# A change to a kernel

A Trainium2 kernel in raw Bass. Each change is traced through the code before it is run; then its result is given, and at the end why.

## The inputs

From the reference program:

~~~python
kernel_name = 'mk_vit_tower_d4_tok_img768_r4_b3973d'
~~~

The reference program's inputs, by name, type and shape:

~~~text
x: float32 [16, 3, 96, 96]
L0_tok_W: float32 [192, 768]
L0_tok_b: float32 [192]
L0_tok_pos: float32 [1, 36, 192]
L0_attn_W_attn: float32 [192, 576]
L0_attn_b_attn: float32 [576]
L0_attn_W_proj: float32 [192, 192]
L0_attn_b_proj: float32 [192]
L0_ffn_router_w: float32 [192, 8]
L0_ffn_router_b: float32 [8]
L0_ffn_w1: float32 [8, 192, 512]
L0_ffn_w2: float32 [8, 192, 512]
L0_ffn_w3: float32 [8, 512, 192]
L1_attn_qkv_w: float32 [576, 192]
L1_attn_proj_w: float32 [192, 192]
L1_attn_proj_b: float32 [192]
L1_ffn_qkv_w: float32 [192, 2304]
L1_ffn_qkv_b: float32 [2304]
L1_ffn_q_norm_w: float32 [64]
L1_ffn_q_norm_b: float32 [64]
L1_ffn_k_norm_w: float32 [64]
L1_ffn_k_norm_b: float32 [64]
L1_ffn_wg_w: float32 [192, 10]
L1_ffn_wg0_w: float32 [192, 2]
L1_ffn_wg1_w: float32 [192, 2]
L1_ffn_proj_w: float32 [768, 192]
L1_ffn_proj_b: float32 [192]
L2_attn_gamma: float32 [192]
L2_attn_beta: float32 [192]
L2_attn_w_qkv: float32 [192, 2304]
L2_attn_w_out: float32 [768, 192]
L2_attn_b_out: float32 [192]
L2_ffn_w_router: float32 [8, 192]
L2_ffn_expert_bias: float32 [8]
L2_ffn_Wg: float32 [8, 384, 192]
L2_ffn_Wu: float32 [8, 384, 192]
L2_ffn_Wd: float32 [8, 192, 384]
L2_ffn_sg: float32 [384, 192]
L2_ffn_su: float32 [384, 192]
L2_ffn_sd: float32 [192, 384]
L3_attn_Wq: float32 [192, 192]
L3_attn_bq: float32 [192]
L3_attn_Wk: float32 [192, 192]
L3_attn_bk: float32 [192]
L3_attn_Wv: float32 [192, 192]
L3_attn_bv: float32 [192]
L3_attn_Wo: float32 [192, 192]
L3_attn_bo: float32 [192]
L3_ffn_router_w: float32 [16, 192]
L3_ffn_w1: float32 [192, 3072]
L3_ffn_w2: float32 [3072, 192]
~~~

## The kernel

This version passes the check below. Parts that the changes do not touch are left out, as marked.

~~~python
from contextlib import ExitStack
import numpy as np
import concourse.bass as bass
from concourse import mybir
# ... lines 5 to 10 stand in the diff
NC_ = 2
CR = (128, C - 128)
CB = (CR[0], CR[1] + 1)
TP = 96
NG = B * N // TP
TAU = 3
HB = 8
HN = HB * N
NB = N // TAU
TOKF = 768 // 128
VW = 64
# ... lines 22 to 28 left out
        self.fq = heads_of_group * dim
        self.fv = heads_of_group * slot
        self.rows = heads_of_group * stride
        self.tm, self.rope, self.qk_norm = token_major, rope, qk_norm
        self.mask, self.gated, self.double_ln = mask, gated, double_ln
        self.v0 = self.ng * 2 * self.fq
        self.width = self.v0 + self.ng * self.fv
        self.vparts = self.ng * self.fv // 384
        self.vpieces = 4 * self.vparts
        self.units = 2 * self.ng
        self.paired = dim == 16
        self.lag = 2 if qk_norm else 1 if token_major else 0
# ... lines 41 to 44 left out
class Moe:
    def __init__(self, name, slots, chunks, up, act, experts, topk, owner, lag):
        self.name, self.slots, self.chunks, self.up, self.act = name, slots, chunks, up, act
        self.experts, self.topk, self.owner, self.lag = experts, topk, owner, lag
# ... lines 49 to 52 left out
        self.units = slots * self.per
        self.width = chunks * 128 * (2 if up else 1)
    def unit(self, u):
        return u // self.per, u // self.chunks % 2, u % self.chunks
    def expert(self, u):
        s, _, ch = self.unit(u)
# ... lines 59 to 61 left out
    def at(self, i):
# ... lines 63 to 65 left out
        half, slot, ch = n // (2 * self.chunks), n // self.chunks % 2, n % self.chunks
        return self.units - 2 * self.per + slot * self.per + half * self.chunks + ch
    def place(self, u):
        return next(i for i in range(self.units) if self.at(i) == u)
# ... lines 70 to 72 left out
        return sum(self.starts_run(v) for v in range(i + 1)) - 1
    def starts_run(self, i):
        u, before = self.at(i), self.at(i - 1) if i else 0
        return i == 0 or (self.expert(u), self.unit(u)[1]) != (self.expert(before), self.unit(before)[1])
A0 = Attn("l0a", 3, 16, 32, N, True, rope=True, mask="causal")
A1 = Attn("l1f", 2, 64, 64, N, True, qk_norm=True, gated=True)
A2 = Attn("l2a", 2, 64, 64, N, False, double_ln=True)
# ... lines 80 to 82 left out
M2 = Moe("l2f", 9, 3, True, ACT.Silu, 8, 2, [e for e in [8, *range(8)] for _ in range(3)], 17)
# ... lines 84 to 86 left out
A0.then, A1.then, A2.then, A3.then = M0, None, M2, M3
# ... lines 88 to 93 left out
AM0 = {m.name: sum(x.weighted(u) for x in MOES[:i] for u in range(x.units)) for i, m in enumerate(MOES)}
SLOTS = [(m, s) for m in MOES for s in range(m.slots)]
RING = 2
PARTS = 9
# ... lines 98 to 103 stand in the diff
LN0 = [2 * i + 2 * sum(1 for k, a in STAGES[:i] if k == "attn" and a.double_ln) for i in range(len(STAGES))]
TAKEN = [2 * sum(1 for k, _ in STAGES[:i] if k == "attn") for i in range(len(STAGES) + 1)]
YN = [sum(1 for k, _ in STAGES[:i] if k != "moe") for i in range(len(STAGES) + 1)]
XV_N = {"l0a": 0, "l1f": 1, "l2a": 2, "l3a": 3}
CONSTS = ["ident", "posb", "bias0", "mh", "rope", "masks", "bias", "gb", "qn", "ebias", "wr0", "wr1", "wr2", "wr3", "sel"]
# ... lines 109 to 114 stand in the diff
    return MS0[m.name] + s
def slot_before(m, s):
# ... lines 117 to 121 left out
    return sum(SLOTS[i][0].per for i in range(n + 1))
def downs_through(n):
    m, s = SLOTS[n]
    return MU0[m.name] + max(m.place(u) for u in range(s * m.per, (s + 1) * m.per)) + 1
def mixed(m, i):
    return AM0[m.name] + sum(m.weighted(m.at(v)) for v in range(i + 1))
def bass_vit_tower(nc, t, out):
# ... lines 129 to 134 stand in the diff
        PSF = PS[:, :, :].rearrange("p b n -> p (b n)")
        OB = PS[:, 6:8, 0:HN // 2]
        def FB(j, part):
            return PS[:, 4 + 2 * j + part, 0:HN]
        def Y(g):
            return PS[0:TP, (2, 2, 3, 0, 0, 1)[g], (g % TAU % 2) * C:(g % TAU % 2 + 1) * C]
# ... lines 141 to 150 stand in the diff
        mv = sb("mv", [TP, NG, 2])
        var = sb("var", [TP, NG])
# ... lines 153 to 155 left out
        nhalf = sb("nhalf", [128, 16])
# ... lines 157 to 160 left out
        bias = sb("bias", [TP, 6, C])
        gb = sb("gb", [128, 4])
        qn = sb("qn", [128, 4])
        qs = sb("qs", [128, 4])
# ... lines 165 to 171 stand in the diff
        wg = sb("wg", [128, NC_, 3 * C])
        wgp = sb("wgp", [64, 3, C])
        RG = [sb(f"RG{r}", [128, NC_, WG_]) for r in range(RING)]
# ... lines 175 to 182 left out
        rl = sb("rl", [128, 4, 16 * 16])
        rs = sb("rs", [128, 8, 16])
        GP = sb("GP", [128, 2, 6, HB])
        GH = sb("GH", [2 * N, 2, 6, HB])
# ... lines 187 to 193 stand in the diff
        CB2 = sb("CB2", [TP, NG, 32], F32R)
        selr = sb("selr", [128, 24], F32R)
        CT = sb("CT", [128, B * N], F32R)
        with ExitStack() as place:
            def sb1(name, shape, dt=F32):
                return place.enter_context(nc.sbuf_tensor(name, shape, dt))
            QB = [sb1(f"QB{r}", [128, HB, 128]) for r in range(2)]
            KS = [sb1(f"KS{r}", [128, HN]) for r in range(2)]
            VS = sb1("VS", [128, HB, 768])
# ... lines 203 to 212 left out
        def weight(m, e, j):
# ... lines 214 to 218 left out
                flat, e = ACC[:, :, :].rearrange("p g f -> p (g f)"), e - 6
            return flat[:, e * B * N + HN * j:e * B * N + HN * (j + 1)]
# ... lines 221 to 226 stand in the diff
        WH.append(sb("WH1", [128, NC_, WG_], F32R))
        WL.append(sb("WL1", [128, NC_, WG_], F32R))
# ... lines 229 to 234 stand in the diff
            "ln_stats", "ln_rstd", "ln_normed", "ln_turned", "xt0_ready", "xt1_ready", "xv0_ready", "xv1_ready",
            "x_high", "x1_high", "x1_low", "x_split",
# ... lines 237 to 242 stand in the diff
            "comb_made", "ct_ready", "ct_sb", "cb_ready", "cb_sb0", "cb_sb1", "f_sb", "ysum_ready",
            "grid_ready", "grid_sb", "grid_s", "grid_e", "grid_o", "grid_turned", "grid_osb",
            "dve_step", "pool_step",
        )}
        in_att = {n: sem("in_att_" + n) for n in ("l0a", "grid", "l1f", "l2a", "l3a")}
# ... lines 248 to 267 left out
        def turned(j, c, lo, hi):
            return PS[lo:hi, 4 + 2 * j + c, 0:HN]
# ... lines 270 to 283 left out
        def tile(ap2, j, tau, width=TP):
            return ap2[:, HN * j + tau:HN * (j + 1):TAU]
        @block.sync
        def _(sp):
            for k in range(TOKF):
# ... lines 289 to 294 stand in the diff
                sp.dma_start(wp[a.name][:, :, :], t["wp_" + a.name]).then_inc(in_att[a.name], 16)
            def up_weights(m, s):
                w, r, before = m.width, s % RING, slot_before(m, s)
                if before is not None:
                    sp.wait_ge(S["gu_hi"], 2 * (before + 1))
                    sp.wait_ge(S["gu_lo"], 2 * (before + 1))
                sp.dma_start(RG[r][:, 0, 0:w], t["gu_" + m.name][s, 0:128]).then_inc(gu_in[r], 16)
                for half in (0, 64):
                    sp.dma_start(RG[r][half:half + 64, 1, 0:w], t["gu_" + m.name][s, 128:C]).then_inc(gu_in[r], 16)
            def down_weights(m, s):
                r, before = s % RING, slot_before(m, s)
                if before is not None:
                    sp.wait_ge(S["dn_hi"], before + 1)
                    sp.wait_ge(S["dn_lo"], before + 1)
                sp.dma_start(RD[r][:, 0:m.chunks * C], t["wd_" + m.name][s]).then_inc(dn_in[r], 16)
# ... lines 310 to 316 left out
            for c in range(NC_):
                sp.dma_start(wg[0:CB[c], c, :], t[f"wg_{c}"]).then_inc(in_att["grid"], 16)
            sp.dma_start(wgp[:, :, :], t["wgp"]).then_inc(in_att["grid"], 16)
# ... lines 320 to 324 left out
            sp.wait_ge(S["y_ready"], 2)
            qkv(A3)
            proj(A3)
            sp.wait_ge(S["gates_made"], 1)
            for hh in range(2):
                for par in range(2):
                    sp.dma_start(GH[N * hh:N * (hh + 1), par], GP[VW * par:VW * par + N, hh]).then_inc(S["gates_in"], 16)
            sp.wait_ge(S["v_ready"], V0["l2a"])
            sp.wait_ge(S["tm_ready"], TM0["l1f"] + A1.units)
# ... lines 334 to 344 left out
            for j in range(2):
                sp.wait_ge(S["h_out"], j + 1)
                sp.dma_start(out.rearrange("b n f -> (b n) f").rearrange("(j p t) f -> j p (t f)", j=2, t=TAU)[j],
                             H[:, TAU * j:TAU * (j + 1), :].rearrange("p t f -> p (t f)")).then_inc(S["out_written"], 16)
            sp.wait_ge(S["out_written"], 32)
        @block.tensor
# ... lines 351 to 357 stand in the diff
                    for c in range(NC_):
                        x = XN[:, TAU * j + tau, c * 128:c * 128 + CR[c]]
                        last = tr(PS[0:CR[c], 4 + 2 * j + c, tau * TP:(tau + 1) * TP], x, cst[0:TP, 0:TP])
                        if moe and c:
                            last = mm(PS[64:128, 5 + 2 * j, tau * TP:(tau + 1) * TP], x, cst[0:TP, 0:TP],
                                      start=True, stop=True)
# ... lines 364 to 370 stand in the diff
            def router(i, e, stage, j):
                wait_xt(stage, j)
                if j == 0:
                    pe.wait_ge(S["x_split"], 2 * MOES.index(STAGES[stage][1]) + 1)
# ... lines 375 to 380 left out
            def moe(m, stage):
                u0, mi = MU0[m.name], MOES.index(m)
                def hidden(u):
# ... lines 384 to 392 left out
                    for k in ((1, 0) if m.up else (0,)):
                        if m.up and u == 0 and k == 0:
                            pe.wait_ge(S["y_taken"], TAKEN[stage])
# ... lines 396 to 427 left out
                def down(i):
                    u = m.at(i)
                    s, j, ch = m.unit(u)
                    I = u0 + i
# ... lines 432 to 437 left out
                    W, hi, lo = DW[s % RING][:, ch], AH[I % PARTS][:, :], AL[I % PARTS][:, :]
# ... lines 439 to 444 left out
                    mm(FB(j, 1), both, lo, start=False, stop=final).then_inc(S["w3_done"], 1)
# ... lines 446 to 476 left out
            def attention(a, stage):
# ... lines 478 to 486 left out
                def token_major(u):
# ... lines 488 to 493 left out
                    if g == 0:
                        wait_xt(stage, j)
                    for tau in range(TAU):
                        for c in range(NC_):
                            last = mm(PSF[0:TP, 1024 + tau * 2 * a.fq:1024 + (tau + 1) * 2 * a.fq],
                                      tile(XT[0:CB[c], c, 0:B * N], j, tau),
# ... lines 500 to 505 stand in the diff
                    if a.tm:
                        pe.wait_ge(S["tm_done"], TM0[a.name] + u + 1)
# ... lines 508 to 512 left out
                    for k in range(2):
# ... lines 514 to 521 left out
                        elif a.paired:
                            wide = VW if k == 0 else a.fq
                            for r in range(2):
                                for c in range(NC_):
                                    off = (2 * g + k) * a.fq
# ... lines 527 to 532 stand in the diff
                                          TX[u % 2][:, (2 * tau + k) * a.fq:(2 * tau + k + 1) * a.fq],
                                          cst[0:TP, 0:TP])
                        else:
                            for c in range(NC_):
                                off = (2 * g + k) * a.fq
                                last = mm(PS[0:a.fq, k, 0:HN].rearrange("f (b n) -> f b n", b=HB), W[0:CB[c], c, off:off + a.fq],
                                          xv_half(c, j, CB[c]), start=(c == 0), stop=(c == NC_ - 1))
                    last.then_inc(S["qk_ready"], 1)
                def values(j, p):
                    pair, part = 4 * j + p // a.vparts, p % a.vparts
# ... lines 543 to 549 stand in the diff
                    last.then_inc(S["v_ready"], 1)
                def scores(u):
# ... lines 552 to 594 left out
                def output(tiles, groups):
                    for t6 in tiles:
                        for g in groups:
                            last = mm(Y(t6), tile(OT[0:a.fv, g * B * N:(g + 1) * B * N], t6 // TAU, t6 % TAU), P2[:, g, :],
# ... lines 599 to 605 stand in the diff
                for i in range(a.units + lag + 4):
                    if a.tm and i < a.units:
# ... lines 608 to 645 left out
            def grid_attention(stage):
                pe.wait_ge(in_att["grid"], 48)
                for i in range(NG):
# ... lines 649 to 651 left out
                    if ks == 0:
                        wait_xt(stage, j)
# ... lines 654 to 687 left out
            for i, (kind, arg) in enumerate(STAGES):
                if kind == "moe":
                    moe(arg, i)
                elif kind == "attn":
                    attention(arg, i)
                else:
                    grid_attention(i)
# ... lines 695 to 704 stand in the diff
                    xt_copy(copy, 0, j, kind == "grid").then_inc(S["xt0_ready"], 1)
                if kind == "attn":
                    copy(xv_half(0, j, 128).rearrange("k b (m t) -> k t b m", t=TAU),
                         PS[:, 4 + 2 * j, 0:HN].rearrange("k (t b m) -> k t b m", t=TAU, b=HB)).then_inc(S["xv0_ready"], 1)
            def evac_split(k, m, j):
# ... lines 710 to 712 left out
                act.wait_ge(S["ln_turned"], 2 * k + j + 1)
                if j == 0:
                    copy(XT[:, 0, cols], turned(j, 0, 0, 128)).then_inc(S["xt0_ready"], 1)
                copy(XT[0:64, 1, cols], turned(j, 1, 0, 64)).then_inc(S["xt1_ready"], 1)
                if j == 1:
                    act.wait_ge(S["xt0_ready"], XT0_N[k] + 2)
                copy(XH[:, cols], turned(j, 0, 0, 128)).then_inc(S["x_high"], 1)
                copy(X1[:, cols], turned(j, 1, 0, 128)).then_inc(S["x1_high"], 1)
            def up_high(m, s, part):
# ... lines 722 to 726 left out
                activation(WH[r][:, part, 0:m.width], RG[r][:, part, 0:m.width], ACT.Copy).then_inc(S["gu_hi"], 1)
            def down_high(m, s):
# ... lines 729 to 732 left out
                activation(DW[r][:, 0:m.chunks, 0:C], RD[r][:, 0:m.chunks * C].rearrange("p (k f) -> p k f", f=C),
                           ACT.Copy).then_inc(S["dn_hi"], 1)
            def moe(m, k):
                u0, mi = MU0[m.name], MOES.index(m)
                def gate(u):
# ... lines 738 to 743 left out
                    else:
                        if u >= 12 * m.rings:
                            act.wait_ge(S["ah_lo"], u0 + m.place(u - 12 * m.rings) + 1)
                        activation(af(m, u), PS[:, m.bank + u % 2, 0:HN], m.act).then_inc(S["a_ready"], 1)
                def high(i):
# ... lines 749 to 755 left out
                    activation(AH[I % PARTS][:, :], af(m, u), ACT.Copy).then_inc(S["ah_hi"], 1)
                def weights_turned():
                    act.wait_ge(S["ct_ready"], mi + 1)
                    e2 = 2 * m.experts
                    activation(CT[0:e2, :].rearrange("p (j n) -> p j n", j=2), PS[0:e2, 4:7:2, 0:HN],
                               ACT.Copy).then_inc(S["ct_sb"], 1)
                def spread(e):
                    act.wait_ge(S["cb_ready"], 16 * mi + 2 * e + 1)
                    activation(weight(m, e, 0), PS[:, 6, 0:HN], ACT.Copy).then_inc(cb_sb[0], 1)
# ... lines 765 to 788 left out
                for j in range(2):
                    act.wait_ge(S["w3_done"], u0 + m.half_end(j))
                    for part in range(2):
                        activation(summed(m, j, part), FB(j, part), ACT.Copy).then_inc(S["f_sb"], 1)
# ... lines 793 to 795 left out
            def router_squares(i, w):
# ... lines 797 to 801 left out
                activation(x, x, ACT.Square, scale=4.0).then_inc(S["r_square"], 1)
                act.wait_ge(S["r_square"], n + 2)
                activation(x, x, ACT.Square).then_inc(S["r_exp"], 1)
            def router_exp(i, w, rows):
                act.wait_ge(S["r_shift"], i + 1)
                activation(rl[0:rows, 1, 0:w], rl[0:rows, 0, 0:w], ACT.Exp).then_inc(S["r_exp"], 1)
            def attention(a, stage):
                u0 = UNIT0[a.name]
                def keys(u):
# ... lines 811 to 831 left out
                    elif a.qk_norm:
                        activation(o, i, ACT.Identity, bias=qn[:, 3:4], scale=qn[:, 2:3]).then_inc(S["k_sb"], 1)
                    else:
                        activation(o, i, ACT.Copy).then_inc(S["k_sb"], 1)
                def queries(u):
# ... lines 837 to 841 left out
                    for h in range(a.hg):
# ... lines 843 to 845 left out
                        else:
                            rows = VW + a.fq
                            o = QB[u % 2][0:rows, 0:HB // 2, h * N:(h + 1) * N].rearrange("f i (m t) -> f t i m", t=TAU)
                            last = activation(o, PS[0:rows, 0, 0:HN // 2].rearrange("f (t i m) -> f t i m", t=TAU, m=NB), ACT.Copy,
                                              scale=mh[0:rows, h:h + 1])
                    last.then_inc(S["q_sb"], 1)
                def vals(j, p):
                    act.wait_ge(S["v_ready"], V0[a.name] + j * a.vpieces + p + 1)
                    o = 384 * (p % a.vparts)
                    activation(VS[:, 4 * j + p // a.vparts, o:o + 384], PS[:, 4 + 2 * j + p % 2, 0:384],
                               ACT.Copy).then_inc(S["v_sb"], 1)
# ... lines 857 to 861 left out
                def probs_turned(u):
# ... lines 863 to 867 left out
                    activation(view(PT[u % 2][:, :]), view(PS[:, 4, :]), ACT.Copy).then_inc(S["pt_sb"], 1)
                def outs(u):
# ... lines 870 to 873 left out
                    activation(OT[0:a.fv, o:o + HN].rearrange("f (i r n) -> f r i n", i=4, r=2),
                               OB[0:a.fv, :, :].rearrange("f r (i n) -> f r i n", i=4), ACT.Copy).then_inc(S["o_sb"], 1)
                def square(u):
                    n = u + 1
                    act.wait_ge(S["tm_ready"], TM0[a.name] + n)
                    if u >= 1:
                        act.wait_ge(S["tm_sum"], u)
                    activation(T2[:, :], PSF[0:TP, 1024:1024 + TAU * 256], ACT.Square).then_inc(S["tm_square"], 1)
                    act.wait_ge(S["qk_ready"], u0 + u - 1)
                    activation(TX[u % 2][:, :], PSF[0:TP, 1024:1024 + TAU * 256], ACT.Copy).then_inc(S["tm_taken"], 1)
                lag = a.lag
                for i in range(a.units + lag + 4):
                    if a.qk_norm and i < a.units:
                        square(i)
# ... lines 888 to 894 stand in the diff
                    for p in pieces(a, i):
                        vals(1, p)
# ... lines 897 to 901 left out
                        exps(i - lag - 1)
                    if 0 <= i - lag - 3 < a.units:
# ... lines 904 to 909 stand in the diff
                        down_high(a.then, 0)
                    if a is A0 and i == 7:
                        activation(selr[:, :], sel[:, 0:24], ACT.Copy)
# ... lines 913 to 917 left out
            def exponential(j):
                act.wait_ge(S["grid_s"], j + 1)
                e = sg1[:, 1, 0:108]
                activation(e, e, ACT.Exp, scale=0.25).then_inc(S["grid_e"], 1)
            def grid_attention(stage):
                for i in range(0, NG):
# ... lines 924 to 926 left out
                    activation(GQ[:, i * 576:(i + 1) * 576].rearrange("p (n w) -> p n w", n=2),
                               PS[0:TP, 2 * (i % 2):2 * (i % 2) + 2, 0:288], ACT.Copy).then_inc(S["grid_sb"], 1)
                    if i == NG - 2:
                        exponential(0)
                for j in range(2):
                    for g in range(TAU * j, TAU * (j + 1)):
                        act.wait_ge(S["grid_turned"], g + 1)
                        activation(GT[:, 3 * g * TP:3 * (g + 1) * TP], PS[0:64, 4 + g % 2, 0:3 * TP],
                                   ACT.Copy).then_inc(S["grid_osb"], 1)
# ... lines 936 to 940 left out
            for i, (kind, arg) in enumerate(STAGES):
                if kind == "moe":
                    moe(arg, i)
                    continue
# ... lines 945 to 951 stand in the diff
                    continue
                grid_attention(i)
        @block.vector
        def _(dve):
# ... lines 956 to 961 left out
            def statistics(n, src, j):
# ... lines 963 to 969 left out
                V.tensor_scalar(var[:, TAU * j:TAU * (j + 1)], mv[:, TAU * j:TAU * (j + 1), 1], EPS, None,
                                ALU.add).then_inc(S["ln_stats"], 1)
            def normalised(n, src, j):
                dve.wait_ge(S["ln_rstd"], n + 1)
                for g in range(TAU * j, TAU * (j + 1)):
                    last = V.tensor_scalar(XN[:, g, 0:C], src[:, g, 0:C], mv[:, g, 0:1], rstd[:, g:g + 1],
                                           ALU.subtract, ALU.mult)
# ... lines 977 to 989 stand in the diff
                kind, a = STAGES[k]
                double = kind == "attn" and a.double_ln
# ... lines 992 to 1005 left out
            def rotate(a, u):
# ... lines 1007 to 1018 left out
                V.tensor_tensor(TX[u % 2][:, 0:2 * TAU * VW].rearrange("p (n x) -> p n x", x=VW)[:, :, 0:a.fq],
                                T2[:, f2:2 * f2].rearrange("p (n x) -> p n x", x=a.fq),
                                t2.rearrange("p (n x) -> p n x", x=a.fq), ALU.add).then_inc(S["tm_done"], 1)
# ... lines 1022 to 1028 left out
            def second_half_in(k):
                kind, a = STAGES[k]
                if kind != "moe":
                    evac_xt(k, kind, a, 0)
                layer_norm(k, 1)
                if a is A0:
# ... lines 1035 to 1040 stand in the diff
                V.tensor_tensor(WL[r][:, part, 0:m.width], RG[r][:, part, 0:m.width],
                                WH[r][:, part, 0:m.width].bitcast(F32), ALU.subtract).then_inc(S["gu_lo"], 1)
            def down_low(m, s):
# ... lines 1044 to 1047 left out
                V.tensor_tensor(W[:, :, C:256], raw[:, :, 128:C], W[:, :, 128:C].bitcast(F32),
                                ALU.subtract).then_inc(S["dn_lo"], 1)
            def split_x(m, j):
                mi, cols = MOES.index(m), slice(HN * j, HN * (j + 1))
                dve.wait_ge(S["x_high"], 2 * mi + j + 1)
                V.tensor_tensor(XL[:, cols], turned(j, 0, 0, 128), XH[:, cols].bitcast(F32),
                                ALU.subtract).then_inc(S["x_split"], 1)
                dve.wait_ge(S["x1_high"], 2 * mi + j + 1)
                V.tensor_tensor(X1[64:128, cols], turned(j, 1, 64, 128), X1[64:128, cols].bitcast(F32),
                                ALU.subtract).then_inc(S["x1_low"], 1)
# ... lines 1058 to 1136 left out
            def router_scaled(m, view):
# ... lines 1138 to 1142 left out
                V.tensor_tensor(CB2[:, :, e:2 * e], c, CB2[:, :, 0:e].bitcast(F32),
                                ALU.subtract).then_inc(S["comb_made"], 1)
            def centre(n):
                c, g = n // A1.ng, n % A1.ng
                if n == 0:
                    dve.wait_ge(in_att["l1f"], 48)
# ... lines 1149 to 1156 left out
            def moe(m, k):
                u0, mi = MU0[m.name], MOES.index(m)
                def product(u):
                    U = u0 + u
                    dve.wait_ge(S["sg_ready"], SG0[m.name] + u + 1)
                    if u >= 12 * m.rings:
                        dve.wait_ge(S["ah_lo"], u0 + m.place(u - 12 * m.rings) + 1)
                    V.tensor_tensor(af(m, u), SG[u % 2][:, :], PS[:, 2 + u % 2, 0:HN], ALU.mult).then_inc(S["a_ready"], 1)
                def weigh(i):
# ... lines 1166 to 1168 left out
                    V.tensor_tensor(af(m, u), af(m, u), PS[:, m.run(i) % 2, 0:HN], ALU.mult).then_inc(S["am_ready"], 1)
                def low(i):
                    u, I = m.at(i), u0 + i
                    dve.wait_ge(S["ah_hi"], I + 1)
                    V.tensor_tensor(AL[I % PARTS][:, :], af(m, u), AH[I % PARTS][:, :].bitcast(F32),
                                    ALU.subtract).then_inc(S["ah_lo"], 1)
# ... lines 1175 to 1177 left out
                def second_half_split():
                    dve.wait_ge(S["ln_turned"], 2 * k + 2)
                    V.tensor_copy(XT[:, 0, HN:], turned(1, 0, 0, 128)).then_inc(S["xt0_ready"], 1)
                    split_x(m, 1)
                for u in range(m.units + m.lag):
                    if m.up and u < m.units:
# ... lines 1184 to 1189 stand in the diff
                        router_half(m, view)
                    if u == (4 if m is M0 else 5):
# ... lines 1192 to 1216 left out
            def stream(k, j):
                kind, a = STAGES[k - 1] if k else ("patch", None)
# ... lines 1219 to 1226 left out
                elif kind == "moe":
                    dve.wait_ge(S["ysum_ready"], 2 * MOES.index(a) + j + 1)
                    g, pair, third = TAU * j, PS[0:TP, 4 + 2 * j, 0:2 * C], PS[0:TP, 5 + 2 * j, 0:C]
# ... lines 1230 to 1280 left out
            def attention(a, stage):
                u0 = UNIT0[a.name]
                def normalised_heads(u):
# ... lines 1284 to 1286 left out
                    V.tensor_tensor(tx, tx, ssq[:, 2, :].unsqueeze(2).to_broadcast([TP, 12, 64]),
                                    ALU.mult).then_inc(S["tm_done"], 1)
                def mean_square(u):
                    dve.wait_ge(S["tm_square"], u + 1)
                    link(V.tensor_reduce(ssq[:, 0, :], T2[:, :].rearrange("p (h d) -> p h d", d=64), X, ALU.add))
                    V.tensor_scalar(ssq[:, 1, :], ssq[:, 0, :], 1.0 / 64, EPS, ALU.mult, ALU.add).then_inc(S["tm_sum"], 1)
# ... lines 1293 to 1306 left out
                def shift(u):
# ... lines 1308 to 1319 left out
                    V.tensor_tensor(e, s, mx.unsqueeze(2).to_broadcast([a.rows, HB, N]),
                                    ALU.subtract).then_inc(S["s_taken"], 1)
                def norm(u):
# ... lines 1323 to 1328 left out
                    if a.gated:
# ... lines 1330 to 1332 left out
                        pairs = inv.rearrange("p (i r) -> p r i", r=2)
# ... lines 1334 to 1338 left out
                    V.tensor_tensor(PN[u % 2][0:a.rows, :, 0:N], e, inv.unsqueeze(2).to_broadcast([a.rows, HB, N]),
                                    ALU.mult).then_inc(S["p_sb"], 1)
                lag = a.lag
                for i in range(a.units + lag + 4):
# ... lines 1343 to 1357 left out
                        up_low(a.then, 0, i - 5)
                    if a.then and i == 7:
# ... lines 1360 to 1365 stand in the diff
                    dve.wait_ge(S["grid_sb"], 3 * j + 3)
                    prod, q, k = grid_product(j)
                    link(V.tensor_tensor(prod.rearrange("p (q k f) -> p q k f", q=3, k=3), q, k, ALU.mult))
# ... lines 1369 to 1374 left out
                    V.tensor_tensor(e3, s3, mx.unsqueeze(3).to_broadcast([TP, 3, 12, 3]),
                                    ALU.subtract).then_inc(S["grid_s"], 1)
# ... lines 1377 to 1391 left out
                                link(last)
                    last.then_inc(S["grid_o"], 1)
# ... lines 1394 to 1399 stand in the diff
            for i, (kind, arg) in enumerate(STAGES):
                if i == 0 or STAGES[i - 1][0] != "attn":
# ... lines 1402 to 1412 left out
        def _(pool):
# ... lines 1414 to 1433 left out
            for i, (kind, arg) in enumerate(STAGES):
                double, moe = kind == "attn" and arg.double_ln, kind == "moe"
                if arg is A0 or arg is A1:
                    pads(arg)
                for j in range(2):
                    for second in range(2 if double else 1):
                        pool.wait_ge(S["ln_stats"], n + 1)
                        r = rstd[:, TAU * j:TAU * (j + 1)]
                        G.tensor_tensor(r, var[:, TAU * j:TAU * (j + 1)], nhalf[0:TP, 0:TAU], ALU.pow).then_inc(S["ln_rstd"], 1)
# ... lines 1443 to 1447 left out
                if kind != "moe":
                    pool.wait_ge(S["ln_normed"], 2 * i + 2)
                    G.tensor_tensor(H[:, :, :], H[:, :, :], bias[:, 1 + y, :].unsqueeze(1).to_broadcast([TP, NG, C]),
                                    ALU.add).then_inc(S["bias_added"], 1)
                    y += 1
                elif arg.up:
                    mi, u0 = MOES.index(arg), MU0[arg.name]
                    for n_ in range(arg.units):
# ... lines 1456 to 1461 left out
                        G.tensor_tensor(af(arg, u), af(arg, u), weight(arg, e, j), ALU.mult).then_inc(S["am_ready"], 1)
                if kind == "attn" and arg.qk_norm:
                    for u in range(arg.units):
                        pool.wait_ge(S["tm_sum"], u + 1)
                        G.tensor_tensor(ssq[:, 2, :], ssq[:, 1, :], nhalf[0:TP, 0:12], ALU.pow).then_inc(S["tm_rstd"], 1)
def layouts(a):
# ... lines 1468 to 1472 left out
    def chunks(w, b=None):
        o = z(128, NC_, w.shape[1])
        for c in range(NC_):
            o[0:CR[c], c] = w[128 * c:128 * c + CR[c]]
        if b is not None:
            o[CR[1], 1] = b
        return o
    def attn(at, wq, wk, wv, wo, bq, bk, bv):
# ... lines 1481 to 1509 left out
    def moe(m, gate, up, down):
# ... lines 1511 to 1519 left out
    t["wr2"] = chunks(a["L2_ffn_w_router"].T)
    t["wr3"] = chunks(a["L3_ffn_router_w"].T)
    t["bias0"] = np.broadcast_to(a["L0_tok_b"], (TP, C))
# ... lines 1523 to 1529 stand in the diff
    t["ident"] = np.eye(128, dtype=f)
    sel = z(128, 24 + 64)
# ... lines 1532 to 1567 left out
~~~

## The check

Each version is built for the chip and then run in the instruction-level simulator with its race detector on. The run must end, and the outputs must be finite and agree with the reference within bounds. A version can fail by a data race, a semaphore race, a deadlock, NaN or inf, wrong values, a read of memory that it has not written, or a refusal by the build. The simulator fills memory that was never written with NaN and refuses most reads of bytes that still belong to an earlier tile. The race detector takes semaphore waits and drains, with what follows from them, as order. Queue order serves between TensorE's matmuls and transposes, except in the row-tile case below; on another engine it does not order a compute instruction's write after an earlier compute instruction's read, whatever the distance. It also counts as data races, when nothing orders them, two engines on one PSUM bank and 32-partition quadrant, reads included; two matmuls from different row tiles of one tiling mode into one bank and quadrant; and two Pool instructions in which different Q7 cores both read or both write the same 16 partitions, the cores being counted from each operand's start partition. A wait on an engine's compute instruction covers its earlier compute instructions. Most reads of SBUF or PSUM bytes last written under another tensor's name are refused, padding included.

## Change 1, to the kernel above

~~~diff
--- before.py
+++ after.py
@@ -5,6 +5,7 @@
 ALU = mybir.AluOpType
 ACT = mybir.ActivationFunctionType
 F32 = mybir.dt.float32
+F32R = mybir.dt.float32r
 BF16 = mybir.dt.bfloat16
 X = mybir.AxisListType.X
 B, N, C = 16, 36, 192
@@ -98,6 +99,7 @@
 WG_ = 1024
 GRP = 14
 STAGES = [("attn", A0), ("moe", M0), ("grid", None), ("attn", A1), ("attn", A2), ("moe", M2), ("attn", A3), ("moe", M3)]
+XT1_N = [2 * sum(1 for k, a in STAGES[:i] if a is not A2) for i in range(len(STAGES))]
 XT0_N = [2 * sum(1 for k, a in STAGES[:i] if k != "attn" or a.tm) for i in range(len(STAGES))]
 PADDED = [A0, A1, A3]
 ROUTER = {"l0f": (0, 8), "l2f": (2, 8), "l3f": (3, 16)}
@@ -109,6 +111,9 @@
 def pieces(a, i):
     n = 4 if a.tm else 3
     return range(a.vpieces * (i - 1) // n, a.vpieces * i // n) if 1 <= i <= n else ()
+W2 = [(0, 1536, 2304), (1, 1536, 2304), (0, 0, 768), (1, 0, 768), (0, 768, 1536), (1, 768, 1536)]
+def w2_needed(col):
+    return next(2 * (i // 2 + 1) for i, (_, lo, hi) in enumerate(W2) if lo <= col < hi)
 def second_half(stage, a):
     return {A0: 3, A1: 4, A2: 6, A3: 3}[a]
 def slot_index(m, s):
@@ -129,6 +134,9 @@
     with ExitStack() as ctx:
         def sb(name, shape, dt=F32):
             return ctx.enter_context(nc.sbuf_tensor(name, shape, dt))
+        def over(name, shape):
+            with ExitStack() as place:
+                return place.enter_context(nc.sbuf_tensor(name, shape, F32R))
         def sem(name):
             return ctx.enter_context(nc.semaphore(name))
         PS = ctx.enter_context(nc.psum_tensor("PS", [128, 8, 512], F32))
@@ -141,10 +149,12 @@
         H = sb("H", [TP, NG, C])
         XN = sb("XN", [TP, NG, 256])
         XT = sb("XT", [128, NC_, B * N])
+        W2H = over("W2H", [128, NC_, A2.width])
         ACC = sb("ACC", [128, NG, C])
         BIG = sb("BIG", [128, TOKF * B * N])
         OT = sb("OT", [128, 6 * B * N])
         WTOK = OT[:, 0:TOKF * C].rearrange("p (k f) -> p k f", k=TOKF)
+        X2H = over("X2H", [128, NC_, B * VW])
         MIX = sb("MIX", [128, NC_ * B * VW])
         XV = MIX[:, :].rearrange("k (c n) -> k c n", c=NC_)
         st = sb("st", [TP, NG, 6])
@@ -165,7 +175,9 @@
         ebias = sb("ebias", [TP, 8])
         sel = sb("sel", [128, 24 + 64])
         wr = [sb(f"wr{i}", [128, NC_, e]) for i, e in enumerate((8, GRP, 8, 16))]
-        wqkv = {a.name: sb("wqkv_" + a.name, [128, NC_, a.width]) for a in (A0, A1)}
+        wqkv = {"l0a": sb("wqkv_l0a", [128, NC_, A0.width])}
+        W2L = over("W2L", [128, NC_, A2.width])
+        wqkv["l1f"] = sb("wqkv_l1f", [128, NC_, A1.width])
         wp = {a.name: sb("wp_" + a.name, [a.fv, a.ng, C]) for a in (A0, A1, A2)}
         wqkv["l3a"], wp["l3a"] = wqkv["l0a"], wp["l0a"]
         wqkv["l2a"] = wqkv["l1f"]
@@ -187,7 +199,6 @@
         maxp = sb("maxp", [TP, NG])
         top8 = sb("top8", [TP, NG, 8])
         sg1 = sb("sg1", [TP, 3, 216])
-        F32R = mybir.dt.float32r
         WH = [sb("WH0", [128, NC_, WG_], F32R)]
         WL = [sb("WL0", [128, NC_, WG_], F32R)]
         DW = [sb("DW0", [128, 4, 2 * C], F32R)]
@@ -221,6 +232,20 @@
         def picks(m, e):
             c = e if m.experts == 8 else 8 + e
             return selr[:, c:c + 1].to_broadcast([128, 128])
+        def w2_high(c, lo, hi):
+            return W2H[:, c, lo:hi]
+        def w2_low(c, lo, hi):
+            return W2L[:, c, lo:hi]
+        def x2(part, j):
+            x = (X2H[:, 0, :], XVL[:, :], X2H[:, 1, :])[part]
+            return x if j is None else x.rearrange("k (b n) -> k b n", b=B)[:, HB * j:HB * (j + 1), 0:N]
+        def x2_full(c, j):
+            x = XT[:, 0, HN * j:HN * (j + 1)] if c == 0 else rl[:, :, :].rearrange("p k e -> p (k e)")[:, HN * j:HN * (j + 1)]
+            return x.rearrange("k (b n) -> k b n", b=HB)
+        def by_time(x):
+            return x.rearrange("k b (m t) -> k t b m", t=TAU)
+        def turned_by_time(j, c, lo, hi):
+            return turned(j, c, lo, hi).rearrange("k (t b m) -> k t b m", t=TAU, b=HB)
         XH = sb("XH", [128, B * N], F32R)
         XL = sb("XL", [128, B * N], F32R)
         X1 = sb("X1", [128, B * N], F32R)
@@ -229,6 +254,7 @@
         DW.append(sb("DW1", [128, 4, 2 * C], F32R))
         AH = [sb(f"AH{r}", [128, HN], F32R) for r in range(PARTS)]
         AL = [sb(f"AL{r}", [128, HN], F32R) for r in range(PARTS)]
+        XVL = sb("XVL", [128, B * VW], F32R)
         S = {n: sem(n) for n in (
             "in_first", "in_const", "gu_in0", "gu_in1", "dn_in0", "dn_in1", "out_written", "h_out",
             "centred", "patch_summed", "pads",
@@ -237,6 +263,7 @@
             "tm_ready", "tm_square", "tm_taken", "tm_sum", "tm_rstd", "tm_done", "qk_ready", "q_sb", "k_sb", "v_ready", "v_sb",
             "s_ready", "s_taken", "e_ready", "p_sb", "pt_ready", "pt_sb", "o_ready", "o_sb", "y_ready",
             "bias_added", "y_taken", "qk_pads",
+            "w2_hi", "w2_lo", "x2_made", "x2_hi",
             "logits", "gates_made", "gates_in", "r_shift", "r_tanh", "r_half", "r_square", "r_exp",
             "g_ready", "sg_ready", "a_ready", "am_ready", "ah_hi", "ah_lo", "w3_done",
             "gu_hi", "gu_lo", "dn_hi", "dn_lo",
@@ -289,6 +316,11 @@
                 sp.dma_start(WTOK[:, k, :], t["wtok"][:, k, :]).then_inc(in_patch[k], 16)
                 sp.dma_start(BIG[:, k * B * N:(k + 1) * B * N], t["patch"][:, k, :]).then_inc(in_patch[k], 16)
             def qkv(a):
+                if a is A2:
+                    sp.dma_start(wqkv[a.name][:, 0, :], t["wqkv_l2a_0"]).then_inc(in_att[a.name], 16)
+                    for half in (0, 64):
+                        sp.dma_start(wqkv[a.name][half:half + 64, 1, :], t["wqkv_l2a_1"][0:64]).then_inc(in_att[a.name], 16)
+                    return
                 for c in range(NC_):
                     sp.dma_start(wqkv[a.name][0:CB[c], c, :], t[f"wqkv_{a.name}_{c}"]).then_inc(in_att[a.name], 16)
             def proj(a):
@@ -351,7 +383,7 @@
         def _(pe):
             mm, tr = nc.tensor.matmul, nc.tensor.transpose
             def turn(k, j):
-                moe = STAGES[k][0] == "moe"
+                moe = STAGES[k][0] == "moe" or STAGES[k][1] is A2
                 for tau in range(TAU):
                     if tau == 0:
                         pe.wait_ge(S["ln_normed"], 2 * k + j + 1)
@@ -364,7 +396,7 @@
                 last.then_inc(S["ln_turned"], 1)
             def wait_xt(k, j):
                 pe.wait_ge(S["xt0_ready"], XT0_N[k] + j + 1)
-                pe.wait_ge(S["xt1_ready"], 2 * k + j + 1)
+                pe.wait_ge(S["xt1_ready"], XT1_N[k] + j + 1)
             def wait_xv(a, j):
                 pe.wait_ge(S["xv0_ready"], 2 * XV_N[a.name] + j + 1)
                 pe.wait_ge(S["xv1_ready"], 2 * XV_N[a.name] + j + 1)
@@ -500,6 +532,10 @@
                                       W[0:CB[c], c, g * 2 * a.fq:(g + 1) * 2 * a.fq],
                                       start=(c == 0), stop=(c == NC_ - 1))
                     last.then_inc(S["tm_ready"], 1)
+                def split_products(o, pairs):
+                    for n, (w, x) in enumerate(pairs):
+                        last = mm(o, w, x, start=(n == 0), stop=(n == len(pairs) - 1))
+                    return last
                 def qk(u):
                     g, j = a.unit(u)
                     U = u0 + u
@@ -527,6 +563,13 @@
                                     last = mm(PS[VW * r:VW * r + wide, k, 0:HN // 2].rearrange("f (b n) -> f b n", n=N),
                                               W[0:CB[c], c, off:off + wide], xv_half(c, j, CB[c])[:, r:HB:2, :],
                                               start=(c == 0), stop=(c == NC_ - 1))
+                        elif a is A2:
+                            o = (2 * g + k) * a.fq
+                            pe.wait_ge(S["w2_lo"], w2_needed(o))
+                            last = split_products(PS[:, k, 0:HN].rearrange("f (b n) -> f b n", b=HB), [
+                                (w2_high(0, o, o + a.fq), x2(0, j)), (w2_high(0, o, o + a.fq), x2(1, j)),
+                                (w2_low(0, o, o + a.fq), x2(0, j)), (w2_high(1, o, o + a.fq), x2(2, j)),
+                                (w2_low(1, o, o + a.fq), x2(2, j))])
                         elif a.tm:
                             for tau in range(TAU):
                                 last = tr(PS[0:a.fq, k, tau * TP:(tau + 1) * TP],
@@ -543,7 +586,15 @@
                     wait_xv(a, j)
                     if p >= 2:
                         pe.wait_ge(S["v_sb"], V0[a.name] + j * a.vpieces + p - 1)
-                    for c in range(NC_):
+                    if a is A2:
+                        lo, rows = a.v0 + 384 * part, slice(2 * pair * VW, 2 * (pair + 1) * VW)
+                        hi = lo + 384
+                        pe.wait_ge(S["w2_lo"], w2_needed(lo))
+                        last = split_products(PS[:, 4 + 2 * j + p % 2, 0:384], [
+                            (x2(0, None)[:, rows], w2_high(0, lo, hi)), (x2(1, None)[:, rows], w2_high(0, lo, hi)),
+                            (x2(0, None)[:, rows], w2_low(0, lo, hi)), (x2(2, None)[:, rows], w2_high(1, lo, hi)),
+                            (x2(2, None)[:, rows], w2_low(1, lo, hi))])
+                    for c in range(0 if a is A2 else NC_):
                         last = mm(PS[:, 4 + 2 * j + p % 2, 0:384], XV[0:CB[c], c, 2 * pair * VW:2 * (pair + 1) * VW],
                                   W[0:CB[c], c, a.v0 + 384 * part:a.v0 + 384 * (part + 1)],
                                   start=(c == 0), stop=(c == NC_ - 1))
@@ -599,7 +650,7 @@
                                       start=(g == 0 and t6 % TAU != 1), stop=(g == a.ng - 1), skip_group_check=True)
                     return last
                 lag = a.lag
-                pe.wait_ge(in_att[a.name], 48)
+                pe.wait_ge(in_att[a.name], 64 if a is A2 else 48)
                 pe.wait_ge(S["in_const"], 16 * (len(consts) - FIRST))
                 if a.gated:
                     pe.wait_ge(S["centred"], 1)
@@ -695,10 +746,20 @@
         @block.scalar
         def _(act):
             activation = nc.scalar.activation
+            def x2_high(k, j):
+                for c in range(NC_):
+                    act.wait_ge(S["x2_made"], 2 * j + c + 1)
+                    activation(x2(2 * c, j), x2_full(c, j), ACT.Copy).then_inc(S["x2_hi"], 1)
+            def w2_split(n):
+                if n == 0:
+                    gaps = X2H[:, :, :].rearrange("p c (b n) -> p (c b) n", n=VW)[:, :, N:]
+                    activation(gaps, nhalf[:, 0:1].unsqueeze(2).to_broadcast([128, NC_ * B, VW - N]), ACT.Copy, scale=0.0)
+                    act.wait_ge(in_att["l2a"], 64)
+                    act.wait_ge(S["tm_sum"], A1.units)
+                c, lo, hi = W2[n]
+                activation(w2_high(c, lo, hi), wqkv["l2a"][:, c, lo:hi], ACT.Copy).then_inc(S["w2_hi"], 1)
             def evac_xt(k, kind, a, j):
                 def copy(o, i):
-                    if kind == "attn" and a.double_ln:
-                        return activation(o, i, ACT.Identity, bias=gb[:, 2:3], scale=gb[:, 0:1])
                     return activation(o, i, ACT.Copy)
                 act.wait_ge(S["ln_turned"], 2 * k + j + 1)
                 if kind != "attn" or a.tm:
@@ -888,7 +949,10 @@
                     if i == 0:
                         for p in range(a.vpieces):
                             if p == second_half(stage, a):
-                                evac_xt(stage, "attn", a, 1)
+                                if a is A2:
+                                    x2_high(stage, 1)
+                                else:
+                                    evac_xt(stage, "attn", a, 1)
                             vals(0, p)
                             if a.gated and p == 7:
                                 router_exp(1, HB * GRP, 128)
@@ -904,6 +968,9 @@
                         probs_turned(i - lag - 3)
                     if 0 <= i - lag - 4 < a.units:
                         outs(i - lag - 4)
+                    if a is A1 and i >= a.units + lag + 1:
+                        for n in range(2):
+                            w2_split(2 * (i - a.units - lag - 1) + n)
                     if a.then and 4 <= i < 6:
                         up_high(a.then, 0, i - 4)
                     if a.then and i == 6:
@@ -945,7 +1012,10 @@
                 y += 1
                 if arg is A3:
                     clear_pairs()
-                evac_xt(i, kind, arg, 0)
+                if arg is A2:
+                    x2_high(i, 0)
+                else:
+                    evac_xt(i, kind, arg, 0)
                 if kind == "attn":
                     act.wait_ge(S["in_const"], 16 * (len(consts) - FIRST))
                     attention(arg, i)
@@ -977,13 +1047,23 @@
                 return last
             def evac_xt(k, kind, a, j):
                 def copy(o, i):
-                    if kind == "attn" and a.double_ln:
-                        return V.tensor_scalar(o, i, gb[0:64, 1:2], gb[0:64, 3:4], ALU.mult, ALU.add)
                     return V.tensor_copy(o, i)
+                if a is A2:
+                    dve.wait_ge(S["ln_turned"], 2 * k + j + 1)
+                    for c in range(NC_):
+                        V.tensor_scalar(by_time(x2_full(c, j)), turned_by_time(j, c, 0, 128), gb[:, c:c + 1],
+                                        gb[:, 2 + c:3 + c], ALU.mult, ALU.add).then_inc(S["x2_made"], 1)
+                    for c in range(NC_):
+                        dve.wait_ge(S["x2_made"], 2 * j + c + 1)
+                        dve.wait_ge(S["x2_hi"], 2 * j + c + 1)
+                        rows = slice(64 * c, 128)
+                        V.tensor_tensor(x2(1 + c, j)[rows], x2_full(c, j)[rows], x2(2 * c, j)[rows].bitcast(F32),
+                                        ALU.subtract).then_inc(S[f"xv{c}_ready"], 1)
+                    return
                 dve.wait_ge(S["ln_turned"], 2 * k + j + 1)
                 xt_copy(copy, 1, j, kind == "grid").then_inc(S["xt1_ready"], 1)
                 if kind == "attn":
-                    dve.wait_ge(S["xt1_ready"], 2 * k + j + 1)
+                    dve.wait_ge(S["xt1_ready"], XT1_N[k] + j + 1)
                     V.tensor_copy(xv_half(1, j, CB[1]), XT[0:CB[1], 1, HN * j:HN * (j + 1)].rearrange("k (b n) -> k b n", b=HB)
                                   ).then_inc(S["xv1_ready"], 1)
             def layer_norm(k, j, parts=(0, 1, 2)):
@@ -1035,6 +1115,11 @@
                     first_rotation(a)
                 if kind != "moe":
                     evac_xt(k, kind, a, 1)
+            def w2_split(n):
+                dve.wait_ge(S["w2_hi"], n + 1)
+                c, lo, hi = W2[n]
+                V.tensor_tensor(w2_low(c, lo, hi), wqkv["l2a"][:, c, lo:hi], w2_high(c, lo, hi).bitcast(F32),
+                                ALU.subtract).then_inc(S["w2_lo"], 1)
             def up_low(m, s, part):
                 r = s % RING
                 dve.wait_ge(S["gu_hi"], 2 * slot_index(m, s) + part + 1)
@@ -1184,6 +1269,8 @@
                         product(u)
                     if u == 1:
                         second_half_split()
+                    if m is M2 and u == 2:
+                        V.memset(XV[:, 1, :].rearrange("p (b n) -> p b n", n=VW)[:, 2:, N:], 0.0)
                     if u == 3:
                         view = router_shift(m)
                     if u == 4 and m is not M0:
@@ -1360,6 +1447,12 @@
                         down_low(a.then, 0)
                     if 0 <= i - a.first_out - 1 < 3:
                         layer_norm(stage + 1, 0, (i - a.first_out - 1,))
+                    if a is A1 and i >= a.units + lag + 2:
+                        for n in range(2):
+                            w2_split(2 * (i - a.units - lag - 2) + n)
+                    if a is A2 and i == 0:
+                        for n in range(4, 6):
+                            w2_split(n)
             def grid_attention():
                 qkv = GQ.rearrange("p (j k f) -> p j k f", j=2, k=3)
                 for j in range(2):
@@ -1394,6 +1487,7 @@
                     dve.wait_ge(S["grid_o"], j + 1)
             V.memset(CT[:, :].bitcast(F32), 0.0)
             V.memset(CB2[:, :, :].bitcast(F32), 0.0)
+            V.memset(XVL[:, :].bitcast(F32), 0.0)
             V.memset(MIX[:, :], 0.0)
             link(V.memset(XT[64:65, 1, :], 1.0))
             dve.wait_ge(S["in_first"], 16 * FIRST)
@@ -1523,7 +1617,9 @@
     t["bias"] = np.broadcast_to(np.stack([a[n] for n in (
         "L0_attn_b_proj", "L1_attn_proj_b", "L1_ffn_proj_b", "L2_attn_b_out", "L3_attn_bo")]), (TP, 5, C))
     t["posb"] = np.broadcast_to(a["L0_tok_pos"].reshape(1, NB, TAU, C), (HB, NB, TAU, C)).reshape(TP, TAU, C)
-    t["gb"] = np.concatenate([chunks(a[n][:, None])[:, :, 0] for n in ("L2_attn_gamma", "L2_attn_beta")], axis=1)
+    gb = np.concatenate([chunks(a[n][:, None])[:, :, 0] for n in ("L2_attn_gamma", "L2_attn_beta")], axis=1)
+    gb[64:, 1::2] = gb[0:64, 1::2]
+    t["gb"] = gb
     t["qn"] = np.stack([np.concatenate([a["L1_ffn_" + n]] * 2) for n in
                         ("q_norm_w", "q_norm_b", "k_norm_w", "k_norm_b")], axis=1)
     t["ebias"] = np.broadcast_to(a["L2_ffn_expert_bias"], (TP, 8))
~~~

### Trace

1. The diff, hunk by hunk.
- `F32R` moves to module level; new helpers `XT1_N`, `W2`, `w2_needed`.
- `over(name, shape)` allocates an F32R SBUF tensor in a local `ExitStack` and frees it on return.
- `W2H` comes before `ACC`, `X2H` before `MIX`, `W2L` before `wqkv_l1f`; `XVL` is a plain allocation.
- Views `w2_high`, `w2_low`, `x2`, `x2_full` (over `XT` and `rl`); semaphores `w2_hi`, `w2_lo`, `x2_made`, `x2_hi`.
- SP `qkv(A2)`: three DMAs. PE: `turn` duplicates chunk 1 for A2, five-matmul groups in `qk` and `values`, `in_att` wait 64.
- ACT: `x2_high`, `w2_split`. DVE: new `evac_xt` branch, `w2_split`, two memsets.
- Host: `gb` rows 64.. duplicated.

2. Where do the overlays land? A freed tensor's address goes to the next allocation, if the allocator is a stack. `X2H` is 2 × 1024 × 4 = 8192 bytes, the size of `MIX`. A2: `fq` = 128, `fv` = 128, and width 2304 in `W2` gives `ng` = 6, `v0` = 1536, `vparts` = 2, `vpieces` = 8, `units` = 12. `W2H` is 2 × 2304 × 4 = 18432 bytes. It covers `ACC` (6 × 192 × 4 = 4608) and `BIG` (6 × 576 × 4 = 13824) exactly: 4608 + 13824 = 18432. `W2L` is 18432 bytes, placed just before `wqkv_l1f`. A1 has the same head shape, so `W2L` lies on `wqkv_l1f`, which is also `wqkv["l2a"]`. Net growth is `XVL`, 4096 bytes; the total cannot be formed from the printed lines.

3. Does the low split destroy its own input? DVE `w2_split(n)` reads `wqkv["l2a"][:, c, lo:hi]` and writes `w2_low(c, lo, hi)` at the same offsets, element for element in place. ACT has read that range first: `dve.wait_ge(S["w2_hi"], n + 1)`. The six ranges of `W2` are disjoint, so no range is read under the old name after being written as `W2L`. Rows: chunk 0 is loaded on 128 partitions, chunk 1 on 0:64 and 64:128, so all bytes read are written. Four DMAs with `proj` give 64, matched by both waits.

4. Bias row. `CB[1]` = 65 carried a ones row; the new chunk-1 load takes `[0:64]` only. The printed `bias` list names only `L2_attn_b_out` for A2, and the printed inputs hold no qkv bias for it.

5. Counts for `w2_split`. A1 has `lag` 2, `units` 12, so i runs 0..17. ACT: i = 15, 16, 17 give n = 0,1; 2,3; 4,5. DVE: i = 16, 17 give n = 0..3, and A2 at i = 0 gives n = 4, 5. `w2_needed`: column 1536 → 2, column 0 → 4, column 768 → 6. PE's `values` waits for 2, `qk` with g ≤ 2 (o ≤ 640) for 4, g ≥ 3 for 6. All are reachable, each semaphore has one incrementing engine.

6. `XT1_N`. Stages 0..4 give 2k; A2 is stage 4 and no longer increments `xt1_ready`; stage 5 gives 8, stage 6 gives 10, stage 7 gives 12. DVE's A2 branch increments `xv0_ready` and `xv1_ready` once per half each, keeping `2 * XV_N + j + 1`. `xv0_ready` is now incremented by DVE at stage 4 and by ACT elsewhere; each is behind `ln_turned` of its stage, which follows PE's earlier waits on the same semaphore.

7. PSUM sharing. For A2 only DVE reads `turned_by_time(j, c, 0, 128)`, banks 4+2j+c; ACT reads SBUF copies after `x2_made`. PE's `values` writes those banks after `wait_xv`, which covers DVE's reads. Rows 64:128 of chunk 1 are written by the `moe and c` matmul. No collision here.

8. The `gaps` write. ACT in `w2_split(0)`, at i = 15 of A1, writes columns 36:64 of all 32 blocks of `X2H`, before its two waits. These bytes are `XV`, which PE's `values` read whole rows of in A1. ACT's `vals` waited on `v_ready` for every piece by i = 4, so PE's reads are covered. The padding becomes zero under `X2H`; `x2_high` then writes columns 0:36 of both chunks on 128 partitions. PE's reads of `X2H` follow `xv*_ready`, behind `x2_hi`, which covers ACT's earlier `gaps` write. In chunk 1, DVE rewrites rows 64:128 in place after `x2_hi`.

9. ACT writing `W2H` over `ACC` and `BIG` during late A1. The only waits in `w2_split` itself are `in_att["l2a"]` and `tm_sum` ≥ 12. The second suggests `T2` lives in `ACC`: DVE's `mean_square` read it before incrementing `tm_sum`. The definitions at lines 203 to 212 are left out, so other tenants cannot be listed.

10. `rl` as scratch. It holds 1024 floats per partition, 576 are used. The router of A1's gate uses it early in A1; DVE writes it at stage 4 after `ln_turned`. ACT's last access is at A1 p = 7, covered through PE. M2's router rewrites it under the same name.

11. Return of `MIX` for A3. After A2 all 8192 bytes were last written as `X2H`. A3's `values` reads `XV[0:CB[c], c, 2*pair*VW:2*(pair+1)*VW]`, whole 128-column pairs with padding columns 36:64. `evac_xt` rewrites only `xv_half`, which matches `[:, b, 0:N]`. The new memset is `XV[:, 1, :]...[:, 2:, N:]`: chunk 1 only, blocks 2..15 only. That leaves chunk 0's padding and chunk 1's blocks 0 and 1, 18 blocks of 28 columns. Is anything else writing them as `MIX`? `MIX` carries a name suggesting reuse by the MoE stage, and `weight` or `summed` may place data there: two experts' weights are 2 × 576 = 1152 floats = 1024 + 128, exactly chunk 0 plus two blocks of chunk 1. That fits the slice `2:` precisely: flat columns 0:1152 are rewritten in M2 under `MIX`, and the memset covers the rest. The defining lines are left out, but the arithmetic closes the gap.

12. Ones row of chunk 1. A3's DVE copy writes `xv_half(1, j, 65)` from `XT[0:65, 1]`, and `XT[:, 1]` is untouched by the A2 branch, so row 64 keeps 1.0. The memset at M2 u = 2 follows DVE's wait on `ln_turned` 2k+2, covering PE's A2 reads; A3's read follows `xv1_ready`.

13. Products. Chunk 0: hi·hi, hi·lo, lo·hi. Chunk 1: duplicated high weights against [x high; x low], duplicated low weights against the same; the sum is complete. Outputs are 288 and 384 columns, inside one bank. DVE's two SBUF inputs start on the same partition (0 or 64). `XVL` padding is zeroed by a memset through `.bitcast(F32)` under its own name.

14. Weighing. The semaphore counts close, and the overlays match their neighbours to the byte. The riskiest new access is ACT's write of `W2H` over `ACC` and `BIG`, closed by `act.wait_ge(S["tm_sum"], A1.units)` for `T2`; other tenants are in left-out lines. Second is A3's padding read, closed by the memset and step 11. Third is space, 4096 bytes more. No printed line shows a fault, so the forecast is a pass, with a data race the likeliest alternative.

Verdict before the run: it passes the check (chance of passing: 57 in 100).

### Result

The version read memory that it had not written, or went out of bounds.

~~~text
RuntimeError: Attempt to read data for sbuf tensor XVL (id: 101) accessed memory that's potentially conflicting with
  - TX1 (line 210, 
~~~

## Trying a fix

The message refuses a read of XVL and names TX1, with line 210; the rest is cut. In the failing file line 210 is the return of `sb1`, so TX1 lives in `place`. XVL is allocated after that stack closes: XH to AL take 50176 bytes, and XVL then lands on TX1. DVE zeroes XVL once, before the stages. A1's `square(u)` then writes `TX[u % 2]`, so the zeroes are gone. A2's `evac_xt` rewrites only columns 0:36 of each block of 64, yet `values` reads `x2(1, None)[:, rows]` whole. The plain `XVL` allocation with its early memset sets this off. A repair must zero XVL after the last foreign write and keep it off tensors that A2 may use. TX1's neighbours are left out, so `wg`, 4608 bytes and likely idle after the grid, is safer than the tail.

~~~diff
--- before.py
+++ after.py
@@ -182,4 +182,5 @@
         wqkv["l3a"], wp["l3a"] = wqkv["l0a"], wp["l0a"]
         wqkv["l2a"] = wqkv["l1f"]
+        XVL = over("XVL", [128, B * VW])
         wg = sb("wg", [128, NC_, 3 * C])
         wgp = sb("wgp", [64, 3, C])
@@ -255,5 +256,4 @@
         AH = [sb(f"AH{r}", [128, HN], F32R) for r in range(PARTS)]
         AL = [sb(f"AL{r}", [128, HN], F32R) for r in range(PARTS)]
-        XVL = sb("XVL", [128, B * VW], F32R)
         S = {n: sem(n) for n in (
             "in_first", "in_const", "gu_in0", "gu_in1", "dn_in0", "dn_in1", "out_written", "h_out",
@@ -1448,4 +1448,6 @@
                     if 0 <= i - a.first_out - 1 < 3:
                         layer_norm(stage + 1, 0, (i - a.first_out - 1,))
+                    if a is A1 and i == 0:
+                        V.memset(XVL[:, :].bitcast(F32), 0.0)
                     if a is A1 and i >= a.units + lag + 2:
                         for n in range(2):
@@ -1488,5 +1490,4 @@
             V.memset(CT[:, :].bitcast(F32), 0.0)
             V.memset(CB2[:, :, :].bitcast(F32), 0.0)
-            V.memset(XVL[:, :].bitcast(F32), 0.0)
             V.memset(MIX[:, :], 0.0)
             link(V.memset(XT[64:65, 1, :], 1.0))
~~~

XVL's 4096 bytes fit in `wg`, and the tail allocation goes. The memset in A1 follows DVE's wait on that stage's `ln_turned`, which covers the grid's matmuls, and A2's `xv0_ready` covers the memset for PE. No count changes. The risks are a left-out tenant of `wg` in late A1 or A2, and a second fault behind the first, such as another tenant of ACC or BIG, or the padding A3 reads. A pass is somewhat likelier than not. Chance of passing: 62 in 100.

The patched version read memory that it had not written, or went out of bounds.

~~~text
RuntimeError: Attempt to read data for sbuf tensor MIX (id: 14) accessed memory that's potentially conflicting with
  - X2H (line 139, 
~~~

### A second try, on top of the first

The XVL fault is gone; a second one that it hid now shows. A read under the name MIX meets bytes last written as X2H, whose `over` returns at line 139; the rest of the message is cut. In A1 `w2_split(0)` writes columns 36:64 of all 32 blocks of X2H, which are MIX's bytes. A3's `values` reads whole pairs of XV, 128 columns each, in both chunks, while its copies into `xv_half` rewrite only 36 columns of each block. The change's memset at `m is M2 and u == 2` restores chunk 1 from block 2 on: 14 blocks, and does not touch the other 18. Step 11 rested on M2 rewriting flat columns 0:1152; likely that does not hold. A repair must clear both chunks' padding under MIX before each half of A3 is read. DVE's `evac_xt` can do so behind `ln_turned`, when likely tenants of that half are finished.

~~~diff
--- before.py
+++ after.py
@@ -1064,4 +1064,7 @@
                 xt_copy(copy, 1, j, kind == "grid").then_inc(S["xt1_ready"], 1)
                 if kind == "attn":
+                    if a is A3:
+                        for c in range(NC_):
+                            V.memset(XV[:, c, HB * VW * j:HB * VW * (j + 1)].rearrange("p (b n) -> p b n", n=VW)[:, :, N:], 0.0)
                     dve.wait_ge(S["xt1_ready"], XT1_N[k] + j + 1)
                     V.tensor_copy(xv_half(1, j, CB[1]), XT[0:CB[1], 1, HN * j:HN * (j + 1)].rearrange("k (b n) -> k b n", b=HB)
~~~

Each half clears the padding of its eight blocks in both chunks before `xv1_ready`, and `wait_xv` covers that for PE. ACT writes only columns 0:36 of chunk 0 meanwhile, so the bytes are disjoint. No count and no space changes. The risks are a tenant of MIX from M2 that another engine still uses when half 0 is cleared, a failing read that was not A3's, or a later fault in M3. A pass is likelier than not. Chance of passing: 66 in 100.

The patched version passed the check.

The run confirms that both refused reads are gone; the patched version was not run on a chip. It cures them and keeps the change, but clears chunk 1's blocks from 2 on twice, since the M2 memset stays; no run tested the first patch's hunks one by one, nor the second patch without the first. Both tries guessed at left-out lines, about `wg`'s and `MIX`'s tenants. "A repair must zero XVL after the last foreign write" is false: bytes of its own would keep the first zeros. "A repair must clear both chunks' padding" is too strong: 14 blocks were already cleared.

## Why change 1 failed

The rule for both faults comes from the check: most reads of bytes last written under another tensor's name are refused, padding included. So for those reads each shared byte must be rewritten under the name by which it is read next.

The same late placement served `XH`, `XL`, `X1`, `AH` and `AL`, because each MoE stage rewrites them under their own names before reading. Before the change nothing was laid over `MIX` through `over`, so its padding did not pass to `X2H`.

For `XVL`, the order of the writes decides: zeros come first, the scratch writes after them. For `MIX`, the extent of the rewrite decides: the second run shows that the change's memset and the stages after A2 leave some byte unrestored. Which of the 18 blocks it was is not shown.

On the chip the stale columns sit in the stationary operand and reach only padding partitions of `VS`. Whether they reach the result depends on lines left out, so harm is unsettled (not run).

The trace in hindsight. Step 2 went wrong first: "`XVL` is a plain allocation" (step 1) became "Net growth is `XVL`, 4096 bytes". The same step states that a freed tensor's address goes to the next allocation, but applies this only to `over`. It does not apply it to the printed `with ExitStack() as place:` block.

Step 13 then closed with "`XVL` padding is zeroed by a memset … under its own name", assuming that nothing wrote those bytes between the kernel's start and A2. The position of the allocation, and the attention scratch `QB`, `KS`, `VS` in `sb1`, showed likely sharing before the run.

Step 11 asked the right question and counted the 18 blocks, but closed on guessed lines: "flat columns 0:1152 are rewritten in M2 under `MIX`". The second run contradicts "the arithmetic closes the gap". The patched version clears the padding of every block before A3 reads it, and passes.

Step 14 repeats both errors with "Third is space, 4096 bytes more" and "closed by the memset and step 11". Steps 5 and 6 recount correctly.

To carry over. When a new SBUF tensor is allocated after a scoped block of tensors has been freed, treat it as sharing their bytes. A one-time memset of its padding does not last if those tensors are written later, so check that every byte read was rewritten under the new name since. Check the same for the old tensor when its bytes come back, and do not count a rewrite that no printed line shows.
